# A change to a kernel

A Trainium2 kernel in raw Bass. Each change is traced through the code before it is run; then its result is given, and at the end why.

## The inputs

From the reference program:

~~~python
kernel_name = 'mk_seq_preln_d1_jaxref_r4_23bb2a'
~~~

The reference program's inputs, by name, type and shape:

~~~text
L0_attn_x: float32 [8, 512, 256]
L0_attn_Wq: float32 [256, 256]
L0_attn_bq: float32 [256]
L0_attn_Wk: float32 [256, 256]
L0_attn_bk: float32 [256]
L0_attn_Wv: float32 [256, 256]
L0_attn_bv: float32 [256]
L0_attn_Wo: float32 [256, 256]
L0_attn_bo: float32 [256]
L0_ffn_router_w: float32 [256, 8]
L0_ffn_router_b: float32 [8]
L0_ffn_w_c_fc: float32 [8, 256, 1024]
L0_ffn_b_c_fc: float32 [8, 1, 1024]
L0_ffn_w_gate: float32 [8, 256, 1024]
L0_ffn_b_gate: float32 [8, 1, 1024]
L0_ffn_w_c_proj: float32 [8, 1024, 256]
L0_ffn_b_c_proj: float32 [8, 1, 256]
~~~

## The kernel

This version passes the check below. Parts that the changes do not touch are left out, as marked.

~~~python
import concourse.bass as bass
from concourse import mybir
from contextlib import ExitStack
import numpy as np
F32 = mybir.dt.float32
F32R = mybir.dt.float32r
BF16 = mybir.dt.bfloat16
I32 = mybir.dt.int32
ALU = mybir.AluOpType
ACT = mybir.ActivationFunctionType
AXX = mybir.AxisListType.X
P = 128
BATCH, T, C = 8, 512, 256
TT = T // P
CK = C // P
HEADS, DH = 16, 16
GH = 4
NG = HEADS // GH
# ... lines 19 to 24 left out
E, K, HID = 8, 2, 1024
CAP = int(1.2 * K * T // E)
EROWS = BATCH * CAP
NSLOT = E * EROWS
# ... lines 29 to 43 left out
def wait(eng, sem, n):
    if isinstance(n, int) and n <= 0:
        return
    eng.wait_ge(sem, n)
# ... lines 48 to 51 left out
def there(b, first, last):
    return not isinstance(b, int) or first <= b <= last
# ... lines 54 to 58 left out
class Region:
    def __init__(self, nc, place):
        self.nc, (self.at, self.end) = nc, place
    def skip(self, size):
        self.at += size
    def take(self, name, shape, dt=F32):
        offset = self.at
        self.at += int(np.prod(shape[1:])) * (2 if dt == BF16 else 4)
        assert self.at <= self.end
        return self.nc.alloc_sbuf_tensor_at(name, shape, dt, offset=offset, align_bytes=4)[:]
# ... lines 69 to 73 left out
def attention_phase(nc, d, rt, block, outer):
    ctx = ExitStack()
    with ctx:
        def sb(name, shape, dt=F32):
            return ctx.enter_context(nc.sbuf_tensor(name, shape, dt))
        def sem(name):
            rt[name] = outer.enter_context(nc.semaphore(name))
            return rt[name]
        early, late, kept = (Region(nc, rt[name]) for name in ("early", "late", "kept"))
        rope_table = early.take("rope_table", [P, 2 * T])
        cos, sin = rope_table[:, COS:COS + T], rope_table[:, SIN:SIN + T]
        consts = kept.take("consts_sb", [P, NCONST - 2 * T])
# ... lines 86 to 91 left out
        tri_bf = kept.take("tri_bf", [P, P], BF16)
        ones_bf = kept.take("ones_bf", [P, P], BF16)
        zeros = early.take("zeros", [P, NSLOT * C // P // FILLS])
        wq = [early.take(f"wq_{part}", [P, CK, C], F32R) for part in ("hi", "lo")]
        wk = [early.take(f"wk_{part}", [P, CK, C], F32R) for part in ("hi", "lo")]
        wv = [early.take(f"wv_{part}", [P, CK, C], F32R) for part in ("hi", "lo")]
        wr = kept.take("wr", [P, CK, 32])
        bqk = sb("bqk", [P, 4])
        bv_all = sb("bv_all", [P, C])
        bo_all = kept.take("bo_all", [P, C])
        rb_all = kept.take("rb_all", [P, E])
        attn = late.take("attn", [P, TT, C])
        attnT = late.take("attnT", [P, CK, T])
        xr = late.take("xr", [P, TT, C])
        pv_sb = late.take("pv_sb", [P, T])
        wo = late.take("wo", [P, CK, C])
        hT = late.take("hT", [P, CK, T])
# ... lines 109 to 115 stand in the diff
        rs1 = sb("rs1", [P, 3, TT])
        xn = early.take("xn", [P, TT, C])
        xnT = [early.take(f"xnT_{part}", [P, CK, T], F32R) for part in ("hi", "lo")]
        qk_b = early.take("qk_b", [P, 2, T])
# ... lines 120 to 123 left out
        qst = sb("qst", [ROWS, NG, GH, T], F32R)
        kst = sb("kst", [ROWS, NG, GH, T], F32R)
# ... lines 126 to 128 left out
        rden = kept.take("rden", [P, TT, GH])
        stats2 = kept.take("stats2", [P, TT, 6])
        mv2 = kept.take("mv2", [P, TT, 2])
        rs2 = kept.take("rs2", [P, 3, TT])
        lgT = kept.take("lgT", [P, P])
        logits = kept.take("logits", [P, TT, E])
        top = kept.take("top", [P, 2, TT])
        picked = kept.take("picked", [P, 2, TT])
        eq = kept.take("eq", [P, TT, E])
        onehot = kept.take("onehot", [P, TT, K, E])
        onehot_bf = kept.take("onehot_bf", [P, TT, K, E], BF16)
        posm = kept.take("posm", [P, TT, K, E])
        pos = kept.take("pos", [P, TT, K])
# ... lines 142 to 148 stand in the diff
        pvb = ps[:, 6, :]
        misc = ps[:, 7, :]
        ld_const, ld_w = sem("ld_const"), sem("ld_w")
        ld_proj = [sem(f"ld_proj{i}") for i in range(3)]
        w_high = sem("w_high")
        ld_x, ld_xr, st_x1 = sem("ld_x"), sem("ld_xr"), sem("st_x1")
        st_hilo = [sem(f"st_hilo{c}") for c in range(CK)]
        ld_stack = [sem(f"ld_stack{g}") for g in range(NG)]
        ld_max = sem("ld_max")
        st_zero, st_tok = sem("st_zero"), sem("st_tok")
        made, z_ready = sem("made"), sem("z_ready")
        ld_ones, wr_set = sem("ld_ones"), sem("wr_set")
        p1_done, p2_done, pv_done = sem("p1_done"), sem("p2_done"), sem("pv_done")
        maxT_done, atT_done = sem("maxT_done"), sem("atT_done")
        xT_done, qk_done, v_done = sem("xT_done"), sem("qk_done"), sem("v_done")
        oT_done, o_done, hT_done = sem("oT_done"), sem("o_done"), sem("hT_done")
        lt_done, lg_done, pf_done = sem("lt_done"), sem("lg_done"), sem("pf_done")
# ... lines 166 to 171 left out
        mv1_done, mv2_done, xn_done, h_done = sem("mv1_done"), sem("mv2_done"), sem("xn_done"), sem("h_done")
# ... lines 173 to 176 left out
        dve_step, newton1, newton2 = sem("dve_step"), sem("newton1"), sem("newton2")
        hilo_half = sem("hilo_half")
        sp_passed, dve_passed, pool_passed = sem("sp_passed"), sem("dve_passed"), sem("pool_passed")
# ... lines 180 to 192 stand in the diff
        def bank_of(b, g, u):
            return ps[:, FIRST.index((g, u)), :] if isinstance(b, int) and b == -1 else misc
        def piece_there(b, g, kind):
            s = 4 * b + g
            return {
                "M": there(s, 1, 32) if isinstance(b, int) else True,
                "A": there(s, 3, 34) if isinstance(b, int) else True,
                "X": there(b, -1, 6), "Q": there(b, -1, 6), "V": there(b, -1, 6),
                "T": there(b, 1, 8), "O": there(b, 1, 8),
                "H": there(b, 2, 9), "L": there(b, 2, 9), "R": there(b, 2, 9), "F": there(b, 2, 9),
            }[kind]
        def freed(b, g, kind, n):
            return {
                "M": (negmax_out, 4 * b + g),
                "A": (at_out, 4 * b + g - 2),
                "X": (xl_out, 2 * b + 2 + n + 1),
                "Q": (qk_out, 4 * b + 4 + n + 1),
# ... lines 210 to 215 left out
                "F": (pf_out, b - 2 + 1),
            }[kind]
        def last_piece(b, g, u):
            if isinstance(b, int) and b == -1:
                return None
            keys = sorted(PIECES)
            at = keys.index((g, u))
            for back in range(1, 2 * len(keys)):
                k = at - back
                bb = b if k >= 0 else b - 1
                gg, uu = keys[k % len(keys)]
                kind, n = PIECES[gg, uu]
                if (not isinstance(bb, int) or bb >= -1) and piece_there(bb, gg, kind):
                    if isinstance(bb, int) and bb == -1 and kind not in "XQV":
                        continue
                    return freed(bb, gg, kind, n)
# ... lines 232 to 239 left out
        def in_pairs(bank):
            return ps[:, bank, :].rearrange("p (h k) -> p h k", h=2)
        def scores1(u, width):
# ... lines 243 to 248 stand in the diff
        @block.sync
        def _(sp):
            def load_x(b):
                wait(sp, xn_done, b)
                sp.dma_start(x_in[:], d["x"][bass.ts(b, T), :].rearrange("(t p) c -> p t c", p=P)).then_inc(ld_x, 16)
            def store_hilo(b, n):
                wait(sp, hilo_done, 4 * b + n + 1)
                dst = rt["qk"][b, n % 2, :, bass.ts(n // 2, P), :]
                sp.dma_start(dst.rearrange("h p t -> p h t"), hilo[:, n].bitcast(F32)).then_inc(st_hilo[n // 2], 16)
            def load_stack(b, g):
                wait_apart(sp, st_hilo[g // 2], 32 * (b + 1), sp_passed)
                wait_apart(sp, p2_done, TILES2 * (4 * b + g - 3), sp_passed)
                group = bass.ts(g, GH * DH)
# ... lines 262 to 275 left out
            def body_slot(b, g, u):
                if isinstance(b, int) and (b, g, u) in FIRST_LOAD_AT:
                    rt["load_first_weights"](sp, FIRST_LOAD_AT.index((b, g, u)))
                if u == 0 and g == 0 and there(b, 1, 6):
                    load_x(b + 1)
                if u == 0 and g < 3 and there(b, 1, 7):
# ... lines 282 to 288 stand in the diff
                    sp.dma_start(xr[:], d["x"][bass.ts(b - 1, T), :].rearrange("(t p) c -> p t c", p=P))\
                        .then_inc(ld_xr, 16)
                if (g, u) in ((1, 7), (2, 2), (2, 4), (3, 1)) and there(b, 0, 6):
                    store_hilo(b + 1, ((1, 7), (2, 2), (2, 4), (3, 1)).index((g, u)))
                if (g, u) == (3, 4) and there(b, 1, 8):
                    wait(sp, o_out, 2 * b)
                    sp.dma_start(rt["x1"][bass.ts(b - 1, T), :].rearrange("(t p) c -> p t c", p=P), x1[:])\
# ... lines 296 to 310 left out
            for g in range(1, NG):
# ... lines 312 to 320 left out
        def _(pe):
            mm = nc.tensor.matmul
            def free_banks(s, u, second):
                wait(pe, red_done, 8 * s + u - 1 if there(s, 0, 31) else 8 * 32)
# ... lines 325 to 335 left out
            def mask2(u):
                j = u // 2
                at = P * j - min(P * j, T - 2 * P)
# ... lines 339 to 379 left out
            def turn(dst, src_of, n):
                for k in range(n):
                    last = nc.tensor.transpose(dst[:, bass.ts(k, P)], src_of(k), ident)
                return last
            def piece(b, g, u):
# ... lines 385 to 387 left out
                s, misc = 4 * b + g, bank_of(b, g, u)
# ... lines 389 to 391 left out
                if kind == "M":
                    wait(pe, red_done, 8 * s)
                    nc.tensor.transpose(misc[0:TT * GH, 0:P], mx[:, (g - 1) % 2].rearrange("p h i -> p (h i)"), ident)\
                        .then_inc(maxT_done, 1)
                elif kind == "A":
                    wait(pe, pv_out, s - 2)
                    turn(misc, lambda k: pv_sb[:, bass.ts(k, P)], TT).then_inc(atT_done, 1)
                elif kind == "X":
                    wait(pe, xn_done, b + 2)
                    turn(misc, lambda k: xn[:, k, bass.ts(n, P)], TT).then_inc(xT_done, 1)
                elif kind == "Q":
                    wait(pe, xl_out, 2 * (b + 2))
                    product3(nc, misc, [([w[:, c, bass.ts(n // 2, P)] for w in (wq, wk)[n % 2]], [x[:, c, :] for x in xnT])
                                   for c in range(CK)]).then_inc(qk_done, 1)
                elif kind == "V":
                    for k in range(2):
                        last = product3(nc, misc[:, bass.ts(k, C)],
                                       [([x[:, c, bass.ts(2 * n + k, P)] for x in xnT], [w[:, c, :] for w in wv])
                                        for c in range(CK)])
                    last.then_inc(v_done, 1)
                elif kind == "T":
                    wait(pe, at_out, 4 * b)
                    turn(misc, lambda k: attn[:, k, bass.ts(n, P)], TT).then_inc(oT_done, 1)
                elif kind == "O":
                    wait(pe, oT_out, 2 * b)
                    for k in range(2):
                        for c in range(CK):
                            last = mm(misc[:, bass.ts(k, C)], attnT[:, c, bass.ts(2 * n + k, P)], wo[:, c, :],
                                      start=(c == 0), stop=(c == CK - 1))
# ... lines 421 to 427 stand in the diff
                        for k in range(TT):
                            last = mm(misc[32 * k:32 * k + 32, 0:P], wr[:, c, :], hT[:, c, bass.ts(k, P)],
                                      start=(c == 0), stop=(c == CK - 1))
                    last.then_inc(lt_done, 1)
                elif kind == "R":
                    wait(pe, lt_out, b - 1)
                    turn(misc, lambda k: lgT[:], 1).then_inc(lg_done, 1)
                elif kind == "F":
                    wait(pe, oh_done, b - 1)
                    out = misc[:, 0:TT * K * E].rearrange("p (t k e) -> p t k e", t=TT, k=K)
                    flat = misc[:, 0:TT * K * E]
                    mm(flat, tri_bf[:], onehot_bf[:].rearrange("p t k e -> p (t k e)"), start=True, stop=False)
                    for j in range(TT - 1):
                        mm(out[:, j + 1:TT].rearrange("p t k e -> p t (k e)"), ones_bf[:],
                           onehot_bf[:, j].rearrange("p k e -> p (k e)")
                           .rearrange("p (a n) -> p a n", a=1).to_broadcast([P, TT - 1 - j, K * E]),
# ... lines 444 to 448 left out
            def body(b):
                for g in range(4):
                    s = 4 * b + g
                    for u in range(SLOTS):
                        if (g, u) not in before_late(b):
                            continue
                        first, second = there(b, 0, 7), not isinstance(b, int) or 0 <= s - 2 <= 31
# ... lines 456 to 473 left out
            for g, u in FIRST:
                if PIECES[g, u][0] != "X":
                    pe.wait_ge(w_split, {("Q", 0): 1, ("Q", 1): 2, ("Q", 2): 1, ("Q", 3): 2}.get(PIECES[g, u], 3))
# ... lines 477 to 489 left out
        def _(act):
            A = nc.scalar.activation
            def exps(t, u):
                j, pr = u // 2, u % 2
                q0 = min(P * j, T - 2 * P)
                if u >= PAIRED:
# ... lines 496 to 498 left out
                    A(probs[:, j % 2, 2 * pr:2 * pr + 2, P * j:T],
# ... lines 500 to 502 left out
                for hh in range(2):
# ... lines 504 to 506 left out
                    A(probs[:, j % 2, 2 * pr + hh, P * j:T], ps[:, banks2(u)[hh], P * j - q0:T - q0], ACT.Exp,
                      scale=float(DH) ** -0.5).then_inc(exp_done, 1)
            def max_out(b, g):
                s = 4 * b + g
                wait(act, maxT_done, s)
                wait(act, p2_done, TILES2 * (s - 3) + 1)
# ... lines 513 to 519 stand in the diff
                    wait(act, atT_done, s - 3)
                    A(pv_sb[:], pvb, ACT.Copy).then_inc(pv_out, 1)
                if (g, u) in ((0, 7), (1, 0)) and piece_there(b, g, "X"):
                    n = g
                    wait(act, xT_done, 2 * b + 2 + n + 1)
                    wait(act, v_done, 2 * (b + 1))
                    A(xnT[0][:, n, :], bank_of(b, 0, 6 + n), ACT.Copy).then_inc(xT_out, 1)
                if (g, u - 1) in Q_AT and piece_there(b, g, "Q"):
                    n = Q_AT.index((g, u - 1))
# ... lines 529 to 532 left out
                    A(qk_b[:, n % 2, :], bank_of(b, g, u - 1), ACT.Identity, bias=bqk[:, part:part + 1])\
                        .then_inc(qk_out, 1)
                if (g, u) in ((2, 6), (2, 7)) and piece_there(b, g, "T"):
# ... lines 536 to 538 left out
                    A(attnT[:, n, :], misc, ACT.Copy).then_inc(oT_out, 1)
                if (g, u) in ((0, 2), (0, 3)) and there(b, 2, 9):
                    n = u - 2
                    wait(act, hT_done, 2 * (b - 2) + n + 1)
                    A(hT[:, n, :], misc, ACT.Copy).then_inc(hT_out, 1)
                if (g, u) == (0, 5) and there(b, 2, 9):
                    wait(act, lt_done, b - 1)
                    A(lgT[:], misc[:, 0:P], ACT.Copy).then_inc(lt_out, 1)
                if (g, u) == (1, 4) and there(b, 2, 9):
                    wait(act, dlt_done, b - 1)
                    A(ex[:], dlt[:], ACT.Exp).then_inc(ex_done, 1)
# ... lines 550 to 554 left out
            for n in range(CK):
                act.dma_start(bqk[:, n:n + 1], d["bq"][bass.ts(n, P)].rearrange("(p a) -> p a", a=1)).then_inc(ld_w, 16)
# ... lines 557 to 564 left out
            for i, (raw_w, w) in enumerate(((raw_q, wq), (raw_k, wk), (raw_v, wv))):
                act.wait_ge(ld_proj[i], 16)
                A(w[0], raw_w, ACT.Copy).then_inc(w_high, 1)
# ... lines 568 to 570 left out
            def first_hi(n):
                act.wait_ge(rope_done, n + 1)
                A(hilo[:, n, 0, :], rope_s[:, n % 2, :], ACT.Copy).then_inc(hilo_half, 1)
# ... lines 574 to 586 left out
        def _(dve):
# ... lines 588 to 607 left out
            def normalise(dst, src, mv, rs, done):
                for k in range(TT):
                    ins = V.tensor_scalar(dst[:, k, :], src[:, k, :], mv[:, k, 0:1], rs[:, 1, k:k + 1],
                                          ALU.subtract, ALU.mult)
                ins.then_inc(done, 1)
# ... lines 613 to 619 left out
            def route(chain, b, part):
                if part == 0:
                    wait(dve, lg_done, b - 1)
                    V.tensor_tensor(logits[:], misc[:, 0:P].rearrange("p (t r) -> p t r", t=TT)[:, :, 0:E],
                                    rb_all[:].unsqueeze(1).to_broadcast([P, TT, E]), ALU.add).then_inc(lg_out, 1)
# ... lines 625 to 629 left out
                chain(V.scalar_tensor_tensor(logits[:], onehot[:, :, 0, :], -3e38, logits[:], ALU.mult, ALU.add))
# ... lines 631 to 633 left out
            def probabilities(chain, b):
                wait(dve, ex_done, b - 1)
                pr = rt["prob"][:, bass.ts(b - 2, TT * K)].rearrange("p (t k) -> p t k", k=K)
                chain(V.tensor_scalar(dlt[:], ex[:], 1.0, None, ALU.add))
# ... lines 638 to 640 left out
            def slots(chain, b, part):
                if part == 0:
                    wait(dve, pf_done, b - 1)
                    V.tensor_tensor(posm[:], misc[:, 0:TT * K * E].rearrange("p (t k e) -> p t k e", t=TT, k=K),
                                    onehot[:], ALU.mult).then_inc(pf_out, 1)
                    return
                dve.wait_ge(pf_out, b - 1)
                chain(V.reduce_sum(pos[:], posm[:], AXX))
                chain(V.tensor_scalar(over[:], pos[:], float(CAP - 1), float(NSLOT), ALU.is_gt, ALU.mult))
                chain(V.tensor_scalar(pos[:], pos[:], float(CAP - 1), base[:, 0:1], ALU.min, ALU.add))
# ... lines 651 to 657 stand in the diff
                s = 4 * b + g
                if u == 4 and piece_there(b, g, "A"):
                    at = misc.rearrange("p (t h r) -> p t h r", t=TT, h=GH)
                    wait(dve, atT_done, s - 2)
                    chain(V.reciprocal(rden[:], at[:, :, :, DH]))
# ... lines 663 to 665 left out
                    V.tensor_tensor(attn[:, :, g3 * GH * DH:(g3 + 1) * GH * DH].rearrange("p t (h r) -> p t h r", h=GH),
                                    at[:, :, :, 0:DH], rden[:].unsqueeze(3).to_broadcast([P, TT, GH, DH]),
                                    ALU.mult).then_inc(at_out, 1)
                if (g, u) in ((0, 7), (1, 0)) and there(b, -1, 6):
# ... lines 670 to 674 left out
                if (g, u - 1) in V_AT and there(b, -1, 6):
                    n = V_AT.index((g, u - 1))
                    wait(dve, v_done, 2 * b + 2 + n + 1)
                    wait(dve, pv_done, 16 * b)
                    V.tensor_tensor(v_sb[:, (b + 1) % 2, 2 * n:2 * n + 2, :, 0:DH],
                                    bank_of(b, g, u - 1).rearrange("p (k h r) -> p k h r", k=2, h=HEADS),
                                    bv_all[:].rearrange("p (a h r) -> p a h r", a=1, h=HEADS).to_broadcast([P, 2, HEADS, DH]),
                                    ALU.add).then_inc(v_out, 1)
                if (g, u) in ((3, 2), (3, 3)) and piece_there(b, g, "O"):
# ... lines 684 to 687 left out
                    V.tensor_tensor(x1[:, 2 * n:2 * n + 2, :], misc.rearrange("p (k c) -> p k c", k=2),
                                    xr[:, 2 * n:2 * n + 2, :], ALU.add).then_inc(o_out, 1)
                if (g, u) == (1, 6) and there(b, 2, 9):
                    slots(chain, b, 0)
                if (g, u) in ((0, 6), (1, 1), (1, 2)) and there(b, 2, 9):
                    route(chain, b, ((0, 6), (1, 1), (1, 2)).index((g, u)))
                if there(b, 0, 7):
# ... lines 695 to 701 left out
                if (g, u) == (0, 0) and there(b, -1, 6):
                    wait(dve, ld_x, 16 * (b + 2))
                    layer_stats(chain, x_in, stats1, mv1, mv1_done)
                if (g, u) == (0, 5) and there(b, -1, 6):
                    wait(dve, rs1_done, b + 2)
                    wait(dve, xT_done, 2 * (b + 1))
# ... lines 708 to 714 stand in the diff
                    wait_apart(dve, qk_out, 4 * b + 4 + n + 1, dve_passed)
                    wait_apart(dve, hilo_done, 4 * b + 4 + n - 1, dve_passed)
                    chain(V.stream_shuffle(rope_s[:, n % 2, :], qk_b[:, n % 2, :], [i ^ GH for i in range(32)]))
                    V.tensor_tensor(rope_s[:, n % 2, :], rope_s[:, n % 2, :], sin, ALU.mult).then_inc(sin_done, 1)
                if (g, u) in ((1, 4), (1, 7), (2, 1), (2, 7)) and there(b, -1, 6):
                    n = ((1, 4), (1, 7), (2, 1), (2, 7)).index((g, u))
                    wait(dve, sin_done, 4 * b + 4 + n + 1)
                    wait(dve, cos_done, 4 * b + 4 + n + 1)
                    V.tensor_tensor(rope_s[:, n % 2, :], rope_c[:, n % 2, :], rope_s[:, n % 2, :], ALU.add)\
                        .then_inc(rope_done, 1)
                if (g, u) == (3, 3) and piece_there(b, g, "O"):
                    wait(dve, o_out, 2 * b)
# ... lines 727 to 735 stand in the diff
                    body_slot(chain, b, g, u)
                    if isinstance(b, int) and (b, g, u) in FIRST_SPLIT_AT:
                        rt["split_first_hi"](dve, FIRST_SPLIT_AT.index((b, g, u)))
                return chain if not there(b, -1, 7) else chain.k
# ... lines 740 to 785 left out
        def _(pool):
            G = nc.gpsimd
            def rsqrt(before, mv, rs, done, newton_step):
# ... lines 789 to 794 left out
                step(G.tensor_scalar(v, mv[:, :, 1], EPS, None, ALU.add))
                step(G.tensor_scalar(y.bitcast(I32), v.bitcast(I32), -0.5, RSQRT_MAGIC, ALU.mult, ALU.add))
                for it in range(3):
                    step(G.tensor_tensor(a, y, y, ALU.mult))
                    step(G.tensor_tensor(a, a, v, ALU.mult))
                    step(G.tensor_scalar(a, a, -0.5, 1.5, ALU.mult, ALU.add))
# ... lines 801 to 807 stand in the diff
                if (g, u) == (0, 1) and there(b, -1, 6):
                    wait(pool, mv1_done, b + 2)
                    wait_apart(pool, xn_done, b + 1, pool_passed)
                    rsqrt(b + 1, mv1, rs1, rs1_done, newton1)
                if (g, u) == (3, 4) and there(b, 1, 8):
                    wait(pool, mv2_done, b)
                    wait_apart(pool, h_done, b - 1, pool_passed)
                    rsqrt(b - 1, mv2, rs2, rs2_done, newton2)
                if (g, u - 1) in Q_AT and there(b, -1, 6):
                    n = Q_AT.index((g, u - 1))
                    wait(pool, qk_out, 4 * b + 4 + n + 1)
                    wait(pool, rope_done, 4 * b + 4 + n - 1)
                    G.tensor_tensor(rope_c[:, n % 2, :], qk_b[:, n % 2, :], cos, ALU.mult).then_inc(cos_done, 1)
                first = isinstance(b, int) and b == -1
                if (g, u) in ((1, 5), (2, 2)) and first:
                    n = ((1, 5), (2, 2)).index((g, u)) * 2
                    pool.wait_ge(hilo_half, n + 1)
                    wait(pool, hilo_done, n)
                    G.tensor_tensor(hilo[:, n, 1, :], rope_s[:, n % 2, :], hilo[:, n, 0, :].bitcast(F32),
                                    ALU.subtract).then_inc(hilo_done, 1)
                if (g, u) in ((1, 5), (2, 0), (2, 2), (2, 7)) and not first and there(b, 0, 6):
                    n = ((1, 5), (2, 0), (2, 2), (2, 7)).index((g, u))
                    wait(pool, rope_done, 4 * b + 4 + n + 1)
                    wait_apart(pool, st_hilo[n // 2], 32 * (b + 1), pool_passed)
                    G.tensor_scalar(hilo[:, n, 0, :], rope_s[:, n % 2, :], 1.0, 0.0, ALU.mult, ALU.add)\
                        .then_inc(hilo_half, 1)
                    pool.wait_ge(hilo_half, 4 * b + 4 + n + 1)
                    G.tensor_tensor(hilo[:, n, 1, :], rope_s[:, n % 2, :], hilo[:, n, 0, :].bitcast(F32),
                                    ALU.subtract).then_inc(hilo_done, 1)
                if (g, u) == (2, 1) and there(b, 1, 8):
# ... lines 838 to 851 stand in the diff
                pool.wait_ge(z_ready, 1)
                pool.dma_start(flat[:, bass.ts(n, zeros.shape[1])], zeros[:]).then_inc(st_zero, 16)
            def body(b):
                for n, (g, u) in enumerate(before_late(b)):
                    body_slot(b, g, u)
                    if isinstance(b, int) and b < 2 and n % 5 == 3 and n < 30:
                        fill(6 * b + n // 5)
                    if isinstance(b, int) and (b, g, u) in FIRST_SPLIT_AT:
                        rt["split_first_lo"](pool, FIRST_SPLIT_AT.index((b, g, u)))
            pool.dma_start(kst[ZROW:ROWS].rearrange("r g h t -> r (g h t)"),
                          d["rows"][1:2].bitcast(F32R).to_broadcast([2, NG * GH * T])).then_inc(ld_ones, 16)
            pool.dma_start(qst[ZROW:MROW].rearrange("r g h t -> r (g h t)"), d["rows"][0:1].bitcast(F32R))\
                .then_inc(ld_ones, 16)
            G.memset(zeros[:], 0.0).then_inc(z_ready, 1)
# ... lines 866 to 869 left out
            pool.wait_ge(st_zero, 16 * FILLS)
# ... lines 871 to 875 left out
def channel_order(a):
    return a.reshape(*a.shape[:-1], NG, GH, DH).swapaxes(-1, -2).reshape(a.shape)
# ... lines 878 to 892 left out
def first_weights(nc, d, rt, outer):
    def sem(name):
        rt[name] = outer.enter_context(nc.semaphore(name))
        return rt[name]
# ... lines 897 to 905 left out
    def load_first_weights(sp, part):
        if part == 0:
            sp.wait_ge(rt["xn_done"], BATCH)
            sp.wait_ge(rt["v_done"], 2 * BATCH)
            sp.wait_ge(rt["v_out"], 2 * BATCH)
            sp.wait_ge(rt["st_zero"], 16 * FILLS)
            for c in range(CK):
                sp.wait_ge(rt[f"st_hilo{c}"], 32 * BATCH)
# ... lines 914 to 924 left out
    rt.update(load_weights=load_weights, load_first_weights=load_first_weights,
              split_first_hi=split_first_hi, split_first_lo=split_first_lo)
# ... lines 927 to 936 left out
def expert_phase(nc, d, rt, block):
    FULL = 3 * P
    BLK = ((0, FULL), (FULL, FULL), (2 * FULL, EROWS - 2 * FULL))
    WMAX = BLK[2][1]
    RING = 12
# ... lines 942 to 947 left out
    with ctx:
        def sb(name, shape, dt=F32):
            return ctx.enter_context(nc.sbuf_tensor(name, shape, dt))
        def sem(name):
            return ctx.enter_context(nc.semaphore(name))
# ... lines 953 to 980 left out
        NB = TT * K
# ... lines 982 to 992 left out
        got_low, got_high = ([sem(f"got_{kind}{b}") for b in range(BATCH)] for kind in ("low", "high"))
# ... lines 994 to 1025 left out
        def slots_at(name, e, off, size):
            return rt[name][bass.ds(e * EROWS + off, size), :]
# ... lines 1028 to 1031 left out
        def late_slots(engine, e, c):
            if isinstance(e, int) and e == 0:
                for at in LATE_SLOTS[engine].get(c, ()):
                    rt["late_slot"][engine](*at)
        @block.sync
        def _(sp):
            def load_rows(e, n, par):
                off, width = BLK[n]
                full = width // P
                sp.dma_start(rows[:, par, 0:full], slots_at("tok", e, off, full * P).rearrange("(k p) c -> p k c", p=P))\
                    .then_inc(ld_rows[par], 16)
                if width % P:
                    sp.dma_start(rows[0:width % P, par, full], slots_at("tok", e, off + full * P, width % P))\
                        .then_inc(ld_tail, 16)
            def load_bias(e, epar):
                sp.dma_start(b_proj[:, epar, :], d["bp"][e].to_broadcast([P, C])).then_inc(ld_bp[epar], 16)
            def store(e, n):
                for k, size in tiles(n):
                    q = TB[n] + k
                    wait(sp, tile_out, NTE * e + q + 1)
                    sp.dma_start(slots_at("o", e, BLK[n][0] + P * k, size), o_sb[0:size, q % OB, :]).then_inc(st_o[q % OB], 16)
            def body(half, par):
                e = 2 * half + par
                for n in range(3):
# ... lines 1056 to 1063 left out
                        rt["load_weights"](sp, e + 1, n, 1 - par)
                    e0, n0 = step_of(e, n - 1)
                    if real(e0):
                        store(e0, n0)
                    late_slots("sp", e, 8 * n + HK - 1)
                    if last_rows:
                        sp.wait_ge(turned, 2)
                        sp.wait_ge(rt["st_tok"], 16 * NB * BATCH)
                        load_rows(e2, n2, side(par, n + 1))
                    if n == 0 and real(e + 1):
                        load_bias(e + 1, 1 - par)
            sp.wait_ge(rt["pv_done"], 4 * NG * BATCH)
            sp.wait_ge(rt["h_done"], BATCH - 1)
            load_rows(0, 0, 0)
            sp.dma_start(b_fc[:], d["bf"]).then_inc(ld_once, 16)
            sp.dma_start(b_gate[:], d["bg"]).then_inc(ld_once, 16)
            load_bias(0, 0)
            experts(sp, body)
            store(LAST, 2)
            for stored in st_o:
                sp.wait_ge(stored, 16 * NTE // OB * E)
            for stored in st_y:
                sp.wait_ge(stored, 16 * BATCH // len(y))
            sp.wait_ge(rt["st_x1"], 16 * BATCH)
        @block.tensor
        def _(pe):
            mm = nc.tensor.matmul
            def turn(e, half, epar, n, c):
                par = side(epar, n)
                if c == 0:
                    pe.wait_ge(ld_rows[par], 16 * nth_rows(half, epar, n) + 16)
                    if n == 2:
                        pe.wait_ge(ld_tail, 16 * e + 16)
                if not (isinstance(e, int) and 3 * e + n < 1):
                    pe.wait_ge(xl_done, 2 * (3 * e + n - 1) + c + 1)
                for k, size in tiles(n):
                    last = nc.tensor.transpose(ps[:, TURN + c, P * k:P * k + size], rows[0:size, par, k, bass.ts(c, P)],
                                               ident[0:size, 0:size])
                last.then_inc(turned, 1)
            def up(e, n, par, hc):
# ... lines 1104 to 1109 left out
                for kind, bank, free, done in ((0, FC, fc_out, fc_done), (1, GATE, gated_done, gate_done)):
# ... lines 1111 to 1113 left out
                    product3(nc, ps[:, bank + hc % 2, 0:width],
                            [([w_[:, c, bass.ts(hc, P)] for w_ in w], [x[:, sd, c, 0:width] for x in (xh, xl)])
                             for c in range(CK)]).then_inc(done, 1)
            def project(e, n, par):
                if n == 0:
                    pe.wait_ge(w_ready, 3 * e + 3)
                    if isinstance(e, int) and e == 0:
                        pe.wait_ge(rt["pv_out"], NG * BATCH)
                        pe.wait_ge(rt["pf_out"], BATCH)
# ... lines 1123 to 1164 left out
        def _(act):
            A = nc.scalar.activation
            def silu(e, n, hc):
# ... lines 1168 to 1175 left out
                A(hid[:, hc % 2, 0:width], gated[:, hc % 2, 0:width], ACT.Silu).then_inc(hid_done, 1)
            def batch_rows(name, b):
                return name[bass.ts(b, T), :].rearrange("(t p) c -> p t c", p=P)
            def load_y(b):
                if b == 0:
                    act.wait_ge(w_ready, 3 * E)
                    act.wait_ge(rt["st_x1"], 16 * BATCH)
                if b >= len(y):
                    act.wait_ge(st_y[b % len(y)], 16)
                act.dma_start(y[b % len(y)], batch_rows(rt["x1"], b)).then_inc(ld_y[b % len(y)], 16)
# ... lines 1186 to 1223 left out
        def _(dve):
# ... lines 1225 to 1236 left out
            def hid_lo(n, hc):
                u = 8 * (3 * LAST + n) + hc
                n, hc = (n, hc) if hc >= 0 else (n - 1, HK - 1)
                width, at = BLK[n][1], (8 * n + hc) % RING
# ... lines 1241 to 1244 left out
            def sort_entries():
# ... lines 1246 to 1252 left out
                V.tensor_scalar(in_turn[:, 0], in_turn[:, 1], -1.0, 1.0, ALU.mult, ALU.add).then_inc(sort_step, 1)
                dve.wait_ge(sort_step, 3)
                for k in range(2):
# ... lines 1256 to 1258 left out
                    V.tensor_tensor(share[:, k], share[:, k], part[:], ALU.add).then_inc(sort_step, 1)
# ... lines 1260 to 1273 left out
            def tiles_out(e, half, n, par):
                if n == 0:
                    dve.wait_ge(ld_bp[par], 16 * half + 16)
                for k, size in tiles(n):
# ... lines 1278 to 1283 left out
                    V.tensor_tensor(o_sb[0:size, q % OB, :], ps[0:size, PROJ + q % 2, 0:C], b_proj[0:size, par, :],
                                    ALU.add).then_inc(tile_out, 1)
            def body(half, par):
                e = 2 * half + par
                for n in range(3):
                    width = BLK[n][1]
                    for hc in range(HK):
# ... lines 1291 to 1295 left out
                        V.scalar_tensor_tensor(gated[:, hc % 2, 0:width], ps[:, GATE + hc % 2, 0:width],
                                               b_gate[:, e, hc:hc + 1], fc[:, hc % 2, 0:width],
                                               ALU.add, ALU.mult).then_inc(gated_done, 1)
# ... lines 1299 to 1321 left out
        def _(pool):
            G = nc.gpsimd
            def hid_lo(e, n, hc):
# ... lines 1325 to 1328 left out
                width, at = BLK[n][1], (8 * n + hc) % RING
                pool.wait_ge(ah_done, u + 1)
                G.tensor_tensor(al[:, at, 0:width], hid[:, hc % 2, 0:width], ah[:, at, 0:width].bitcast(F32),
                                ALU.subtract).then_inc(al_done, 1)
            def body(half, par):
# ... lines 1334 to 1337 left out
                for n in range(3):
                    for hc in range(HK):
# ... lines 1340 to 1342 left out
                        if ahead:
                            if isinstance(e, int) and e == 0:
                                if (n, hc) == (0, 0):
                                    pool.wait_ge(rt["pv_done"], 4 * NG * BATCH)
                                if (n, hc) == (1, 0):
                                    pool.wait_ge(rt["o_out"], 2 * BATCH)
# ... lines 1349 to 1355 stand in the diff
                                if n < 2 and not (isinstance(e, int) and e < 1):
                                    pool.wait_ge(gate_done, 24 * e)
                                if n == 2 and not (isinstance(e, int) and e < 1):
                                    pool.wait_ge(proj_done, NTE * e)
                                if not isinstance(e, int):
                                    pool.sem_inc(pool_passed, 1)
                            G.tensor_scalar(w_hi[1 - par][n][:, cols], src, 1.0, 0.0, ALU.mult, ALU.add)\
                                .then_inc(w_split, 1)
                        hid_lo(e, n, hc - 1)
                        if ahead:
                            pool.wait_ge(w_split, 8 * (3 * e + n) + hc + 1)
                            ins = G.tensor_tensor(w_lo[1 - par][n][:, cols], src,
# ... lines 1368 to 1377 left out
            def gather(b, k):
# ... lines 1379 to 1386 left out
                for t in range(TT):
                    col = b * TT + t
                    G.indirect_dma_start(
                        out=buf[:, t, :], out_offset=None, in_=rt["o"][0:there_now],
                        in_offset=bass.IndirectOffsetOnAxis(ap=row_of[:, k, col:col + 1], axis=0),
                        bounds_check=there_now - 1, oob_is_err=False).then_inc((got_low, got_high)[k][b], 16)
# ... lines 1393 to 1401 left out
def build(nc, d):
    ctx = ExitStack()
    with ctx:
        def dram(name, shape):
            return nc.dram_tensor(name, shape, F32, kind="Internal").ap()
        rt = {
# ... lines 1408 to 1416 left out
            "ps": ctx.enter_context(nc.psum_tensor("ps", [P, 8, T], F32)),
# ... lines 1418 to 1453 left out
~~~

## The check

Each version is built for the chip and then run in the instruction-level simulator with its race detector on. The run must end, and the outputs must be finite and agree with the reference within bounds. A version can fail by a data race, a semaphore race, a deadlock, NaN or inf, wrong values, a read of memory that it has not written, or a refusal by the build. The simulator fills memory that was never written with NaN and refuses most reads of bytes that still belong to an earlier tile.

## Change 1, to the kernel above

~~~diff
--- before.py
+++ after.py
@@ -109,7 +109,7 @@
         x1 = late.take("x1", [P, TT, C])
         raw_q, raw_k = (late.take(f"raw_{side}", [P, CK, C]) for side in "qk")
         raw_v = Region(nc, (late.at, late.end)).take("raw_v", [P, CK, C])
-        hn = late.take("hn", [P, TT, C])
+        hn = Region(nc, (late.at - 4 * CK * C * 2, late.end)).take("hn", [P, 2, TT, C])
         x_in = early.take("x_in", [P, TT, C])
         stats1 = sb("stats1", [P, TT, 6])
         mv1 = sb("mv1", [P, TT, 2])
@@ -142,7 +142,7 @@
         over = kept.take("over", [P, TT, K])
         slot_f = kept.take("slot_f", [P, TT, K])
         base = kept.take("base", [P, 1])
-        put_at = kept.take("put_at", [P, TT * K], I32)
+        put_at = kept.take("put_at", [P, 2, TT * K], I32)
         dlt = kept.take("dlt", [P, TT])
         ex = kept.take("ex", [P, TT])
         ps = rt["ps"]
@@ -180,13 +180,14 @@
         PIECES = {
             (0, 0): ("M", 0), (0, 1): ("H", 0), (0, 2): ("H", 1), (0, 3): ("A", 0), (0, 4): ("L", 0), (0, 5): ("R", 0),
             (0, 6): ("X", 0), (0, 7): ("X", 1),
-            (1, 0): ("M", 0), (1, 1): ("Q", 0), (1, 3): ("A", 0), (1, 4): ("Q", 1), (1, 5): ("F", 0),
+            (1, 1): ("Q", 0), (1, 2): ("M", 0), (1, 3): ("A", 0), (1, 4): ("Q", 1), (1, 5): ("F", 0),
             (1, 6): ("Q", 2),
-            (2, 0): ("M", 0), (2, 1): ("Q", 3), (2, 3): ("A", 0), (2, 4): ("V", 0), (2, 5): ("T", 0),
+            (2, 1): ("Q", 3), (2, 2): ("M", 0), (2, 3): ("A", 0), (2, 4): ("V", 0), (2, 5): ("T", 0),
             (2, 6): ("T", 1),
             (3, 0): ("M", 0), (3, 1): ("O", 0), (3, 2): ("O", 1), (3, 3): ("A", 0),
             (3, 5): ("V", 1),
         }
+        M_AT = tuple(next(u for gg, u in PIECES if gg == g and PIECES[gg, u][0] == "M") for g in range(NG))
         V_AT = ((2, 4), (3, 5))
         Q_AT = ((1, 1), (1, 4), (1, 6), (2, 1))
         FIRST = [at for at in sorted(PIECES) if PIECES[at][0] in "XQV"]
@@ -243,6 +244,10 @@
             if u >= PAIRED:
                 return [ps[:, bank, 0:width] for bank in banks1(u)]
             return [in_pairs(banks1(u)[0])[:, hh, 0:width] for hh in range(2)]
+        def slots_at(b):
+            return (3, 1) if b < BATCH else (2, 1)
+        def scatters_at(b):
+            return ((3, 2), (3, 3), (3, 6), (3, 7)) if b < BATCH else ((2, 1), (2, 3), (2, 4), (2, 6))
         def before_late(b):
             return [(g, u) for g in range(NG) for u in range(SLOTS)
                     if not (isinstance(b, int) and b == BATCH) or (g, u) < LATE_FROM]
@@ -282,7 +287,7 @@
                     load_stack(b, g + 1)
                 if u == 0 and g == 3 and there(b, 0, 6):
                     load_stack(b + 1, 0)
-                if u == 1 and piece_there(b, g, "M"):
+                if u == M_AT[g] + 1 and piece_there(b, g, "M"):
                     send_max(b, g)
                 if (g, u) == (1, 4) and there(b, 1, 8):
                     wait(sp, o_out, 2 * (b - 1))
@@ -421,7 +426,7 @@
                     last.then_inc(o_done, 1)
                 elif kind == "H":
                     wait(pe, h_done, b - 1)
-                    turn(misc, lambda k: hn[:, k, bass.ts(n, P)], TT).then_inc(hT_done, 1)
+                    turn(misc, lambda k: hn[:, b % 2, k, bass.ts(n, P)], TT).then_inc(hT_done, 1)
                 elif kind == "L":
                     wait(pe, hT_out, 2 * (b - 1))
                     for c in range(CK):
@@ -513,7 +518,7 @@
                 A(negmax[:, (g - 1) % 2, :], misc[0:TT * GH, 0:P], ACT.Copy, scale=-1.0).then_inc(negmax_out, 1)
             def body_slot(b, g, u):
                 s = 4 * b + g
-                if u == 1 and piece_there(b, g, "M"):
+                if u == M_AT[g] + 1 and piece_there(b, g, "M"):
                     max_out(b, g)
                 if u == 2 and (not isinstance(b, int) or 0 <= s - 3 <= 31):
                     wait(act, pv_done, 4 * (s - 2))
@@ -651,7 +656,8 @@
                 chain(V.scalar_tensor_tensor(slot_f[:], picked[:].rearrange("p k t -> p t k"), -float(EROWS),
                                              pos[:], ALU.mult, ALU.add))
                 chain(V.tensor_copy(rt["slot"][:, bass.ts(b - 2, TT * K)], slot_f[:].rearrange("p t k -> p (t k)")))
-                V.tensor_tensor(put_at[:].rearrange("p (t k) -> p t k", k=K), slot_f[:], over[:], ALU.add)\
+                wait(dve, st_tok, 16 * 8 * (b - 3))
+                V.tensor_tensor(put_at[:, b % 2].rearrange("p (t k) -> p t k", k=K), slot_f[:], over[:], ALU.add)\
                     .then_inc(put_done, 1)
                 chain(V.tensor_scalar(base[:], base[:], float(CAP), None, ALU.add))
             def body_slot(chain, b, g, u):
@@ -708,7 +714,7 @@
                     normalise(xn, x_in, mv1, rs1, xn_done)
                 if (g, u) == (2, 6) and there(b, 2, 9):
                     probabilities(chain, b)
-                if (g, u) == (2, 1) and there(b, 2, 9):
+                if (g, u) == slots_at(b) and there(b, 2, 9):
                     slots(chain, b, 1)
                 if (g, u) in ((1, 3), (1, 6), (2, 0), (2, 5)) and there(b, -1, 6):
                     n = ((1, 3), (1, 6), (2, 0), (2, 5)).index((g, u))
@@ -727,9 +733,9 @@
                     layer_stats(chain, x1, stats2, mv2, mv2_done)
                 if (g, u) == (3, 7) and piece_there(b, g, "O"):
                     wait(dve, rs2_done, b)
-                    wait(dve, st_tok, 16 * 8 * (b - 1))
-                    wait(dve, hT_done, 2 * (b - 1))
-                    normalise(hn, x1, mv2, rs2, h_done)
+                    wait(dve, st_tok, 16 * 8 * (b - 2))
+                    wait(dve, hT_done, 2 * (b - 2))
+                    normalise(hn[:, (b - 1) % 2], x1, mv2, rs2, h_done)
             def body(b):
                 chain = Chain(b)
                 for g, u in before_late(b):
@@ -801,7 +807,6 @@
                     if it < 2:
                         step(G.tensor_tensor(y, y, a, ALU.mult))
                 G.tensor_tensor(y, y, a, ALU.mult).then_inc(done, 1)
-            SCATTER_AT = ((2, 1), (2, 3), (2, 4), (2, 6))
             NEWTON = 13
             def body_slot(b, g, u):
                 s = 4 * b + g
@@ -838,14 +843,14 @@
                     wait(pool, ld_xr, 16 * b)
                     G.tensor_tensor(xr[:], xr[:], bo_all[:].unsqueeze(1).to_broadcast([P, TT, C]), ALU.add)\
                         .then_inc(xr_done, 1)
-                if (g, u) in SCATTER_AT and there(b, 2, 9):
+                if (g, u) in scatters_at(b) and there(b, 2, 9):
                     for n in range(2):
-                        scatter(b, 2 * SCATTER_AT.index((g, u)) + n)
+                        scatter(b, 2 * scatters_at(b).index((g, u)) + n)
             def scatter(b, n):
                 if n == 0:
                     wait_apart(pool, put_done, b - 1, pool_passed)
-                G.indirect_dma_start(out=rt["tok"], out_offset=bass.IndirectOffsetOnAxis(ap=put_at[:, n:n + 1], axis=0),
-                                     in_=hn[:, n // K, :], in_offset=None, bounds_check=NSLOT - 1, oob_is_err=False)\
+                G.indirect_dma_start(out=rt["tok"], out_offset=bass.IndirectOffsetOnAxis(ap=put_at[:, b % 2, n:n + 1], axis=0),
+                                     in_=hn[:, b % 2, n // K, :], in_offset=None, bounds_check=NSLOT - 1, oob_is_err=False)\
                     .then_inc(st_tok, 16)
             def fill(n):
                 flat = rt["tok"].rearrange("n c -> (n c)").rearrange("(p x) -> p x", p=P)
@@ -1349,7 +1354,6 @@
                                 if (n, hc) == (2, 0):
                                     pool.wait_ge(rt["lt_done"], BATCH)
                                     pool.wait_ge(rt["st_x1"], 16 * BATCH)
-                                if (n, hc) == (2, 4):
                                     pool.wait_ge(rt["st_tok"], 16 * NB * BATCH)
                             if hc == 0:
                                 pool.wait_ge(ld_raw[(3 * (1 - par) + n) % 2], 16 * nth_weights(half + par, 1 - par, n) + 16)
~~~

### Trace

1. The hunks, in order.
- `hn` becomes `[P, 2, TT, C]` at `late.at - 4 * CK * C * 2`.
- `put_at` becomes `[P, 2, TT * K]`.
- `PIECES`: M moves from (1,0) and (2,0) to (1,2) and (2,2), and `M_AT` is added.
- `slots_at` and `scatters_at` are added.
- SP `send_max` moves to `M_AT[g] + 1`.
- PE H reads `hn[:, b % 2]`.
- ACT `max_out` moves to `M_AT[g] + 1`.
- DVE waits `st_tok` for `16 * 8 * (b - 3)`, then writes `put_at[:, b % 2]`.
- DVE `slots` part 1 moves to `slots_at(b)`.
- DVE `normalise` waits `st_tok` for `16*8*(b-2)` and `hT_done` for `2*(b-2)`, then writes `hn[:, (b-1) % 2]`.
- Pool drops `SCATTER_AT`; its scatters move and read parity halves.
- Expert pool: the `st_tok` wait moves from (2,4) to (2,0).

2. Space for `hn`. `raw_q` and `raw_k` take 2 x 256 x 4 = 2048 bytes each, so the new start is `late.at - 4096`, the start of `raw_q`. The size is 2 x 4 x 256 x 4 = 8192 bytes, so the end is `late.at + 4096`, the old end. `late.at` no longer advances over `hn`. No later printed line takes from `late`; lines 120 to 123 and 126 to 128 are left out. `put_at` grows by 32 bytes.

3. Does the first `hn` write hit raw weights still being read? It falls at b=1 (3,7). PE waits `w_split` before the first Q and V products, and DVE waits `v_done` and `qk_out` long before b=1 ends. The splits of `raw_q`, `raw_k` and `raw_v` are ordered ahead through those waits. It closes.

4. `hn` halves. Trip b=1 writes half 0, and H and the scatters of b=2 read `b % 2` = 0. Trip b=2 writes half 1. Trip b=3 writes half 0 again: it needs H of b=2, `hT_done` 2, and waits 2*(3-2) = 2; it needs the 8 scatters of b=2, 128, and waits 16*8*1 = 128. Trip b=8 waits 768, the scatters through b=7. The halves are guarded.

5. `put_at` halves. At b=4 half 0 is rewritten, last read by the scatters of b=2: count 128, wait 16*8*1 = 128. At b=9 the wait is 768, the scatters through b=7. Part 1 at (3,1) precedes the scatter at (3,2), which waits `put_done` for b-1. The next `route` starts at (0,6) of the next trip, after (3,1). It closes.

6. The moved M. PE order is now X(0,7), Q(1,1), M(1,2), A(1,3). `last_piece` recomputes the predecessor from sorted `PIECES`: M at (1,2) waits `qk_out` for Q0, which ACT writes at u=2; A at (1,3) waits `negmax_out`, which ACT writes at u=3. ACT reaches u=2 before u=3 in order. M reads `mx[:, (g-1) % 2]`, while the current group's half is g % 2. The second pass works on s-2, so the maximum of s-1 is needed only in the next s. No cycle shows.

7. Symbolic b. `slots_at` compares `b < BATCH` without an `isinstance` guard. If the trip number is a runtime expression, the conditional asks for its truth value. The loop drivers are left out, so nothing is decided.

8. Does the earlier expert wait at (2,0) block the pool before its last scatters? The late slot table is left out. SP waits 1024 before it loads the last rows, apparently for n=2, so the scatters must be issued before PE's n=2 work. `hid_lo` on the pool depends on that work soon after (2,0). This suggests that the scatters are issued before (2,0). No deadlock is shown. The move matches `hn` starting 4096 bytes earlier.

9. Who else relied on the old `normalise` wait? SP starts the expert phase with `pv_done` 128 and `h_done` `BATCH - 1` = 7, then `load_rows(0, 0, 0)`. `h_done` reaches 7 at b=7 (3,7). Before the change that write followed `st_tok` 16*8*6 = 768, six batches scattered. Now it follows 16*8*5 = 640, five batches. The sixth, issued at b=7, also moved later, to (3,2) through (3,7).

10. Which rows need it? CAP = 1228 // 8 = 153, and batch i of expert 0 holds rows 153*i onward. Block 0 is rows 0 to 383, batches 0 to 2: 384 is enough. Block 1 is rows 384 to 767. Batch 5 starts at 765, so rows 765 to 767 are its first three entries and block 1 needs `st_tok` 768. The old guard met this exactly; the new guard is one batch short.

11. Does another wait order the block 1 load? The `last_rows` branch waits `turned` 2 and `st_tok` 1024. `turned` 2 means that block 0 has been transposed, which fits block 2 reusing side 0, hence n=1. Block 1 is loaded in left-out lines 1056 to 1063, where a wait could stand. `pv_done` 128 comes from PE at b=8, g=2; the printed DVE waits before then carry at most 640. The DVE waits for 768 are at b=8 (3,7) and at b=9, and the expert pool wait is at (2,0); all are later than the n=0 load. Issue order on the pool does not help: the Trainium skill, in its DMA page, says that a DMA reading what an earlier one wrote must wait for its semaphore, even on one queue. Scatter and load are on different queues here. The write to rows 765 to 767 and the load of block 1 are unordered as far as the printed lines show.

12. Weighing. The halves of `hn` and `put_at`, the M move and the region overlay hold. The fault ranked first is the `tok` scatter of batch 5 against SP's load of block 1 of expert 0, which lost its transitive `h_done` guard. In time the scatter likely finishes first, so values could well be right, yet the race detector would see no order. The forecast is a data race on DRAM, with doubt left by the unseen load lines.

Verdict before the run: it fails with a data race (chance of passing: 36 in 100).

### Result

The version failed with a semaphore race.

~~~text
SemaphoreRace: DVE (I-7019) waits for semaphore $121 st_tok >= 128, which can be met by Pool (I-8205) (incremented it to 16), Pool (I-8208) (incremented it to 32), Pool (I-8211) (incremented it to 48), Pool (I-8214) (incremented it to 64), Pool (I-8246) (incremented it to 80), Pool (I-8249) (incremented it to 96), Pool (I-8252) (incremented it to 112), Pool (I-8255) (incremented it to 128) and also by Pool (I-8322) (incremented it to 144), Pool (I-8325) (incremented it to 160), Pool (I-8328) (incremented it to 176), Pool (I-8331) (incremented it to 192), Pool (I-8363) (incremented it to 208), Pool (I-8366) (incremented it to 224), Pool (I-8369) (incremented it to 240), Pool (I-8372) (incremented it to 256): on hardware the wait may pass after either.
~~~

## Trying a fix

The message names a DVE wait for `st_tok` >= 128. The first eight increments are trip 2's scatters; those reaching 144 to 256 are trip 3's. The change makes `normalise` in trip 3 wait only for 16*8*(3-2) = 128, at (3,7), though trip 3's scatters start at (3,2). They follow `put_done` from (3,1), where the new wait is 16*8*(3-3) = 0. They are thus ordered neither after the DVE wait nor after trip 2's increments. Trip 4's `put_at` wait for 128 has the same slip. One count, `b - 2` before `put_at`, puts each batch's scatters behind the previous batch's completions, which mends both waits. Separately, as steps 9 to 11 found, `h_done` 7 now carries only 640; SP needs its own wait for 768, likely before block 1.

~~~diff
--- before.py
+++ after.py
@@ -657,5 +657,5 @@
                                              pos[:], ALU.mult, ALU.add))
                 chain(V.tensor_copy(rt["slot"][:, bass.ts(b - 2, TT * K)], slot_f[:].rearrange("p t k -> p (t k)")))
-                wait(dve, st_tok, 16 * 8 * (b - 3))
+                wait(dve, st_tok, 16 * 8 * (b - 2))
                 V.tensor_tensor(put_at[:, b % 2].rearrange("p (t k) -> p t k", k=K), slot_f[:], over[:], ALU.add)\
                     .then_inc(put_done, 1)
@@ -1080,4 +1080,5 @@
             sp.wait_ge(rt["pv_done"], 4 * NG * BATCH)
             sp.wait_ge(rt["h_done"], BATCH - 1)
+            sp.wait_ge(rt["st_tok"], 16 * NB * (BATCH - 2))
             load_rows(0, 0, 0)
             sp.dma_start(b_fc[:], d["bf"]).then_inc(ld_once, 16)
~~~

Every batch's scatters now follow a DVE wait that counts all earlier batches, so no later increment can stand in for a counted one. The SP wait for 768 is safe by the same chain, since trip 8's scatters follow the DVE wait for 768, and it restores the guard for rows 765 to 767. Each awaited scatter is issued in an earlier trip, so no deadlock shows. The moved M pieces and the overlaid `hn`, partly resting on left-out lines, keep some doubt. Chance of passing: 76 in 100.

The patched version passed the check.

The pass confirms that the two edits together satisfy the check; the patched version was not run on a chip. The `put_at` wait cures the reported race. It gives up overlap of successive scatter batches, and with it the use of the second half of `put_at`; `hn` keeps its two halves. The SP wait was not tested alone, and its link to block 1 guesses at left-out load lines.

## Why change 1 failed

Where the increments are of one size, as here, a wait for a count is safe only if each increment outside the count is ordered after the wait or after the increments counted. The message applies that rule. Before the change, `normalise` waited for `16 * 8 * (b - 1)`, every scatter issued so far, and the next batch needed a `put_done` that DVE gave later. On a chip, the total could be met while a scatter still read its half of `hn`, whose rows could then be overwritten (not run).

The trace in hindsight. Step 4 went wrong: it needed "the 8 scatters of b=2, 128", saw a wait for 128, and wrote that the halves "are guarded". It took the first 128 counts to come from b=2. Step 5 closed `put_at` by the same matching of totals. Neither asked which increments could already be issued at the wait. Step 12 carried the error on with "The halves of `hn` and `put_at`, the M move and the region overlay hold."

Steps 9 to 11 named another fault: `h_done` at 7 now implies 640 where 768 was implied before. The arithmetic stands, but no run shows that race. The patched version replaces the lost guard with a direct one, `16 * NB * (BATCH - 2)` on SP.

To carry over. When a change loosens a wait for a count, check more than whether the total matches: list every increment outside the count, and ask of each whether it is ordered after the wait or after the increments counted. If the next batch can be in flight together with the counted one on the same semaphore, the count does not say which batch landed.
